# A change to a kernel

A Trainium2 kernel in Tile for eight cores. Each change is traced through the code before it is run; then its result is given, and at the end why.

## The inputs

From the reference program:

~~~python
kernel_name = 'mk_decoder_preln_d1_seqx_r8_0d26a7'
~~~

The reference program's inputs, by name, type and shape, before any split over the cores:

~~~text
x: bfloat16 [4, 256, 256]
ctx_1024: bfloat16 [4, 256, 128]
L0_attn_q_w: bfloat16 [256, 256]
L0_attn_q_b: bfloat16 [256]
L0_attn_k_w: bfloat16 [256, 256]
L0_attn_k_b: bfloat16 [256]
L0_attn_v_w: bfloat16 [256, 256]
L0_attn_v_b: bfloat16 [256]
L0_attn_o_w: bfloat16 [256, 256]
L0_attn_o_b: bfloat16 [256]
L0_xattn_Wq: bfloat16 [128, 128]
L0_xattn_bq: bfloat16 [128]
L0_xattn_Wk: bfloat16 [128, 128]
L0_xattn_bk: bfloat16 [128]
L0_ffn_W1: bfloat16 [1024, 256]
L0_ffn_W2: bfloat16 [256, 1024]
L0_ffn_W3: bfloat16 [1024, 256]
~~~

## The kernel

This version passes the check below.

~~~python
import ml_dtypes
import numpy as np
import concourse.bass as bass
from concourse import mybir
BF = mybir.dt.bfloat16
F32 = mybir.dt.float32
ALU = mybir.AluOpType
ACT = mybir.ActivationFunctionType
AX = mybir.AxisListType
ENG = mybir.EngineType
CORES = ("core_a", "core_b", "hbm")
def input_shard_spec():
    return {
        "x": (("core_a", "core_b"), None, None),
        "ctx_1024": (("core_a", "core_b"), None, None),
        "L0_ffn_W1": (CORES, None),
        "L0_ffn_W3": (CORES, None),
        "L0_ffn_W2": (CORES, None),
    }
def _hadamard(n):
    h = np.ones((1, 1), np.float32)
    while h.shape[0] < n:
        h = np.block([[h, h], [h, -h]])
    return h
def _signs():
    h8 = _hadamard(8)
    s = np.zeros((32, 4, 2, 8, 32), np.float32)
    for d in range(32):
        for jj in range(4):
            for jl in range(2):
                s[d, jj, jl, :, d] = h8[:, 2 * jj + jl]
    return s.reshape(128, 512)
def kernel(tc, ins, outs):
    nc = tc.nc
    out = outs[0]
    bf = ml_dtypes.bfloat16
    c1_np = np.concatenate([np.eye(128), np.kron(np.eye(8), np.ones((16, 16)))], axis=1).astype(bf)
    c2_np = np.concatenate([_hadamard(128) / 32.0, _signs()], axis=1).astype(bf)
    c3_np = np.zeros((128, 2, 257), np.float32)
    for m in range(2):
        c3_np[:, m, m * 128 : (m + 1) * 128] = np.eye(128)
    c3_np[:, :, 0:256] -= 1.0 / 256
    c3_np[:, :, 256] = 1.0 / 256
    c1_dram = nc.inline_tensor(c1_np, name="c1")
    c2_dram = nc.inline_tensor(c2_np, name="c2")
    c3_dram = nc.inline_tensor(c3_np.astype(bf), name="c3")
    V, S, T, G = nc.vector, nc.scalar, nc.tensor, nc.gpsimd
    def row(ap):
        return ap.rearrange("(a d) -> a d", a=1)
    with (
        tc.sbuf_pool(name="sb", bufs=1) as sb,
        tc.psum_pool(name="pm", bufs=4) as p_m,
        tc.psum_pool(name="pw", bufs=2) as p_w,
        tc.psum_pool(name="pe", bufs=1) as p_e,
        tc.psum_pool(name="pf", bufs=1) as p_f,
        tc.manual_schedule(engines={ENG.PE, ENG.Activation, ENG.DVE, ENG.Pool}),
    ):
        def ps(pool, shape, dtype=F32):
            return pool.tile(shape, dtype, name="bank", tag="bank")
        def tile(name, shape, dtype=BF):
            return sb.tile(shape, dtype, name=name)
        w13a = tile("w13a", [128, 8, 2, 2, 128])
        w2a = tile("w2a", [128, 8, 256])
        every = tile("every", [128, 8, 256])
        xb = tile("xb", [128, 2, 256])
        wkT = tile("wkT", [128, 2, 256])
        wvT = tile("wvT", [128, 2, 256])
        wqT = tile("wqT", [128, 2, 256])
        won = tile("won", [128, 2, 256])
        wqn = tile("wqn", [128, 2, 256])
        c1 = tile("c1s", [128, 256])
        c2 = tile("c2s", [128, 640])
        cx = tile("cx", [128, 2, 128])
        wxq = tile("wxq", [128, 128])
        wxk = tile("wxk", [128, 128])
        cI = tile("cI", [128, 2, 257])
        w13s = tile("w13s", [128, 2, 2, 128])
        w2n = tile("w2n", [128, 256])
        SP = nc.sync
        half = T.snap(T.partition_id() % 2)
        SP.dma_start(out=xb[:], in_=ins["x"][0].rearrange("(h p) d -> p h d", p=128))
        S.dma_start(out=c1[:], in_=c1_dram[:, :])
        SP.dma_start(out=cx[:], in_=ins["ctx_1024"][0].rearrange("(h p) c -> p h c", p=128))
        SP.dma_start_transpose(out=wkT[:], in_=ins["L0_attn_k_w"][:, :])
        SP.dma_start_transpose(out=wvT[:], in_=ins["L0_attn_v_w"][:, :])
        SP.dma_start_transpose(out=w13s[:, 0], in_=ins["L0_ffn_W1"][:, :])
        SP.dma_start_transpose(out=w13s[:, 1], in_=ins["L0_ffn_W3"][:, :])
        ident, mask = c1[:, 0:128], c1[:, 128:256]
        had, sgn = c2[:, 0:128], c2[:, 128:640].rearrange("p (l f) -> p l f", l=2)
        S.preload_act_table_set("natural_log_exp_and_others")
        S.dma_start(out=wqn[:], in_=ins["L0_attn_q_w"].rearrange("(c p) i -> p c i", p=128))
        dum = tile("dum", [128, 256])
        kb = tile("kb", [128, 256])
        vb = tile("vb", [128, 256])
        qb = tile("qb", [128, 256])
        ob = tile("ob", [128, 256])
        obcol = tile("obcol", [128, 2])
        nmean = tile("nmean", [128, 257])
        bq = tile("bq", [128, 1])
        ones2 = tile("ones2", [128, 128])
        vext = tile("vext", [128, 2, 2, 129])
        for z in (dum, kb, vb, qb, ob):
            V.memset(z[:], 0.0)
            if z is kb or z is qb:
                V.memset(z[0:2, :], 1.0)
        V.memset(ones2[:], 0.0)
        V.memset(ones2[0:2, :], 1.0)
        V.memset(nmean[:, 0:256], -1.0 / 256)
        V.memset(nmean[:, 256:257], 1.0 / 256)
        V.memset(vext[:, :, :, 128:129], 1.0)
        G.dma_start(out=wxq[:], in_=ins["L0_xattn_Wq"][:, :])
        G.dma_start(out=wxk[:], in_=ins["L0_xattn_Wk"][:, :])
        G.dma_start(out=bq[:], in_=ins["L0_xattn_bq"].rearrange("(d a) -> d a", a=1))
        G.dma_start(out=kb[0:1, :], in_=row(ins["L0_attn_k_b"]))
        G.dma_start(out=vb[0:1, :], in_=row(ins["L0_attn_v_b"]))
        G.dma_start(out=qb[0:1, :], in_=row(ins["L0_attn_q_b"]))
        G.dma_start(out=cI[:], in_=c3_dram[:, :, :])
        G.dma_start(out=won[:], in_=ins["L0_attn_o_w"].rearrange("(c p) i -> p c i", p=128))
        G.dma_start(out=obcol[:], in_=ins["L0_attn_o_b"].rearrange("(j d) -> d j", d=128))
        G.dma_start(out=ob[0:1, :], in_=row(ins["L0_attn_o_b"]))
        G.dma_start(out=w2n[:], in_=ins["L0_ffn_W2"].rearrange("d (j f) -> (d j) f", j=4))
        G.dma_start(out=c2[:], in_=c2_dram[:, :])
        pdum = ps(p_f, [128, 256])
        def warm(n):
            for _ in range(n):
                T.matmul(pdum[:], dum[:, 0:128], dum[:], start=True, stop=True)
        warm(10)
        st = tile("st", [128, 2, 6], F32)
        mv = tile("mv", [128, 2, 2], F32)
        rs = tile("rs", [128, 2], F32)
        xn = tile("xn", [128, 2, 256])
        xc = tile("xc", [128, 2, 257])
        xnT = tile("xnT", [128, 2, 2, 128])
        ctxT = tile("ctxT", [128, 256])
        mm_ = tile("mm", [128, 128])
        u_ = tile("u", [128, 1], F32)
        rT = tile("rT", [128, 256])
        woTc = tile("woTc", [128, 2, 257])
        kp = tile("kp", [128, 2, 256])
        ek = tile("ek", [128, 2, 256], F32)
        qp = tile("qp", [128, 2, 128])
        eq = tile("eq", [128, 2, 128], F32)
        ksum = tile("ksum", [128, 2], F32)
        mx = tile("mx", [128, 2], F32)
        sm = tile("sm", [128, 2], F32)
        pr = tile("pr", [128, 2, 256])
        dgs = tile("dgs", [128, 2, 257])
        aT = tile("aT", [128, 2, 257])
        def rstd1(h):
            S.activation(out=rs[:, h : h + 1], in_=mv[:, h, 1:2], func=ACT.Ln, bias=1e-5)
            S.activation(out=rs[:, h : h + 1], in_=rs[:, h : h + 1], func=ACT.Exp, scale=-0.5)
        def norm(h):
            V.tensor_scalar(
                out=xn[:, h, :], in0=xb[:, h, :], scalar1=mv[:, h, 0:1], scalar2=rs[:, h : h + 1],
                op0=ALU.subtract, op1=ALU.mult,
            )
        def center(h):
            V.tensor_scalar(out=xc[:, h, 0:256], in0=xb[:, h, :], scalar1=mv[:, h, 0:1], scalar2=None, op0=ALU.subtract)
        def t_x(h):
            p_ = ps(p_m, [128, 2, 128], BF)
            for c in range(2):
                T.transpose(p_[:, c, :], xn[:, h, c * 128 : (c + 1) * 128], ident)
            V.tensor_copy(out=xnT[:, h], in_=p_[:])
        for h in range(2):
            V.bn_stats(out=st[:, h, :], in_=xb[:, h, :])
            V.bn_aggr(out=mv[:, h, :], in_=st[:, h, :])
            rstd1(h)
        pcx = ps(p_w, [128, 256], BF)
        for h in range(2):
            T.transpose(pcx[:, h * 128 : (h + 1) * 128], cx[:, h, :], ident)
        pM = ps(p_e, [128, 129])
        T.matmul(pM[:, 0:128], wxq[:], wxk[:], start=True, stop=True)
        S.copy(out=ctxT[:], in_=pcx[:])
        S.copy(out=mm_[:], in_=pM[:, 0:128])
        pwq = ps(p_w, [128, 2, 256], BF)
        for c in range(2):
            for j in range(2):
                T.transpose(pwq[:, c, j * 128 : (j + 1) * 128], wqn[:, j, c * 128 : (c + 1) * 128], ident)
        S.copy(out=wqT[:], in_=pwq[:])
        norm(0)
        center(0)
        norm(1)
        t_x(0)
        center(1)
        t_x(1)
        V.tensor_copy(out=xc[:, :, 256], in_=mv[:, :, 0])
        def proj(p_, h, w, bias):
            for c in range(2):
                T.matmul(p_[:], xnT[:, h, c, :], w[:, c, :], start=(c == 0), stop=False)
            T.matmul(p_[:], ones2[:], bias[:], start=False, stop=True)
        def elu_relu(e, p):
            S.activation(out=e, in_=p, func=ACT.Relu, scale=-1.0, bias=1.0)
        def elu_exp(e):
            S.activation(out=e, in_=e, func=ACT.Exp, scale=-1.0)
        def elu_max(o, e, p):
            V.tensor_tensor(out=o, in0=e, in1=p, op=ALU.max)
        def v_out(h):
            S.copy(out=vext[:, h, :, 0:128], in_=pv[h][:].rearrange("p (c e) -> p c e", c=2))
        pk_ = [ps(p_m, [128, 256]) for _ in range(2)]
        pv = [ps(p_m, [128, 256]) for _ in range(2)]
        proj(pk_[0], 0, wkT, kb)
        proj(pk_[1], 1, wkT, kb)
        T.matmul(pM[:, 128:129], wxk[:], bq[:], start=True, stop=True)
        V.tensor_copy(out=u_[:], in_=pM[:, 128:129])
        pR = ps(p_w, [128, 256])
        T.matmul(pR[:], mm_[:], ctxT[:], start=True, stop=True)
        elu_relu(ek[:, 0, :], pk_[0][:])
        elu_exp(ek[:, 0, :])
        V.tensor_scalar(out=ek[:, 1, :], in0=pk_[1][:], scalar1=1.0, scalar2=None, op0=ALU.min)
        V.tensor_scalar(out=rT[:], in0=pR[:], scalar1=u_[:], scalar2=None, op0=ALU.add)
        proj(pv[0], 0, wvT, vb)
        proj(pv[1], 1, wvT, vb)
        pen = ps(p_e, [128, 2, 256])
        pq = ps(p_f, [128, 2, 128])
        xnTf = xnT[:].rearrange("p h c t -> p (h c t)")
        for j in range(2):
            T.matmul(pq[:, j, :], qb[:, j * 128 : (j + 1) * 128], ones2[:], start=True, stop=False)
            for c in range(2):
                T.matmul(
                    pq[:, j, :], wqT[:, c, j * 128 : (j + 1) * 128], xnTf[:, bass.ds(half * 256 + c * 128, 128)],
                    start=False, stop=(c == 1),
                )
        for m in range(2):
            T.matmul(pen[:, m, :], rT[:, m * 128 : (m + 1) * 128], ctxT[:], start=True, stop=True)
        S.activation(out=ek[:, 1, :], in_=ek[:, 1, :], func=ACT.Exp, bias=-1.0)
        v_out(0)
        v_out(1)
        elu_max(kp[:, 0, :], ek[:, 0, :], pk_[0][:])
        elu_max(kp[:, 1, :], ek[:, 1, :], pk_[1][:])
        elu_relu(eq[:], pq[:])
        elu_exp(eq[:])
        def rowmax(m):
            V.tensor_reduce(out=mx[:, m : m + 1], in_=pen[:, m, :], axis=AX.X, op=ALU.max, negate=True)
        def softmax_exp(m):
            S.activation(out=pr[:, m, :], in_=pen[:, m, :], func=ACT.Exp, bias=mx[:, m : m + 1], accum_out=sm[:, m : m + 1])
        cc_ctx = tc.collective(
            replica_groups=[list(range(8))], shared_outs=[w13a[:], w2a[:], every[:]], sems=6
        )
        cc = cc_ctx.__enter__()
        inc13 = cc.remote_dma_broadcast_einops(
            w13a[:].rearrange("p r w c h -> p r (w c h)"), w13s[:].rearrange("p w c h -> p (w c h)"),
            remote_sem=cc.sems[0], repeat="R p f -> S p R f",
        )
        kvbd = tile("kvbd", [128, 2, 128])
        kz = tile("kz", [128, 2, 128])
        an = tile("an", [128, 2, 128])
        rz = tile("rz", [128, 2, 128], F32)
        w2u = tile("w2u", [128, 256])
        w2s = tile("w2s", [128, 256])
        pk = ps(p_m, [128, 2, 129])
        for c in range(2):
            for h in range(2):
                T.matmul(pk[:, c, :], kp[:, h, c * 128 : (c + 1) * 128], vext[:, h, c, :], start=(h == 0), stop=(h == 1))
        rowmax(0)
        V.tensor_copy(out=ksum[:], in_=pk[:, :, 128])
        for c in range(2):
            S.activation(out=kz[:, c, :], in_=mask, func=ACT.Copy, scale=ksum[:, c : c + 1])
        rowmax(1)
        softmax_exp(0)
        elu_max(qp[:], eq[:], pq[:])
        V.tensor_tensor(out=kvbd[:], in0=pk[:, :, 0:128], in1=mask.unsqueeze(1).to_broadcast([128, 2, 128]), op=ALU.mult)
        pwo = [ps(p_w, [128, 257]) for _ in range(2)]
        for c in range(2):
            for j in range(2):
                T.matmul(pwo[c][:], won[:, j, c * 128 : (c + 1) * 128], cI[:, j, :], start=(j == 0), stop=(j == 1))
        xcf = xc[:].rearrange("p h d -> p (h d)")
        p1 = ps(p_m, [128, 257])
        for c in range(2):
            T.matmul(p1[:], obcol[:, c : c + 1].to_broadcast([128, 128]), nmean[:], start=(c == 0), stop=False)
        T.matmul(p1[:], ident, xcf[:, bass.ds(half * 257, 257)], start=False, stop=False)
        T.matmul(p1[:, 0:256], ones2[:], ob[:], start=False, stop=False)
        pz = ps(p_m, [128, 2, 128])
        for c in range(2):
            T.matmul(pz[:, c, :], kz[:, c, :], qp[:, c, :], start=True, stop=True)
        for c in range(2):
            S.activation(out=rz[:, c, :], in_=pz[:, c, :], func=ACT.Ln, bias=1e-6)
        for c in range(2):
            S.activation(out=rz[:, c, :], in_=rz[:, c, :], func=ACT.Exp, scale=-1.0)
        softmax_exp(1)
        for c in range(2):
            V.tensor_copy(out=woTc[:, c, :], in_=pwo[c][:])
        pa = ps(p_m, [128, 2, 128])
        for c in range(2):
            T.matmul(pa[:, c, :], kvbd[:, c, :], qp[:, c, :], start=True, stop=True)
        p1T = ps(p_m, [128, 2, 128])
        for j in range(2):
            T.matmul(p1T[:, j, :], xcf[:, bass.ds(half * 257 + j * 128, 128)], ident, start=(j == 0), stop=False)
            T.matmul(p1T[:, j, :], ob[:, j * 128 : (j + 1) * 128], ones2[:], start=False, stop=False)
            for c in range(2):
                T.matmul(p1T[:, j, :], nmean[:, 0:128], obcol[:, c : c + 1].to_broadcast([128, 128]), start=False, stop=False)
        for c in range(2):
            V.tensor_tensor(out=an[:, c, :], in0=pa[:, c, :], in1=rz[:, c, :], op=ALU.mult)
        V.reciprocal(out=sm[:], in_=sm[:])
        for m in range(2):
            V.tensor_scalar(out=dgs[:, m, :], in0=cI[:, m, :], scalar1=sm[:, m : m + 1], scalar2=None, op0=ALU.mult)
        for c in range(2):
            T.matmul(p1[:], an[:, c, :], woTc[:, c, :], start=False, stop=(c == 1))
        for c in range(2):
            for j in range(2):
                T.matmul(p1T[:, j, :], woTc[:, c, j * 128 : (j + 1) * 128], an[:, c, :], start=False, stop=(j == 1 and c == 1))
        pat = []
        for n in range(2):
            pat.append(ps((p_e, p_w)[n], [128, 257]))
            for m in range(2):
                T.matmul(pat[n][:], pr[:, m, n * 128 : (n + 1) * 128], dgs[:, m, :], start=(m == 0), stop=(m == 1))
        pu = ps(p_w, [128, 256])
        for l in range(2):
            T.matmul(pu[:], w2n[:, l * 128 : (l + 1) * 128], sgn[:, l, :], start=(l == 0), stop=(l == 1))
        x1T = tile("x1T", [128, 2, 128])
        x1 = tile("x1", [128, 257], F32)
        st2 = tile("st2", [128, 6], F32)
        mv2 = tile("mv2", [128, 2], F32)
        rs2 = tile("rs2", [128, 1], F32)
        m2 = tile("m2", [128, 1], F32)
        S.copy(out=x1T[:], in_=p1T[:])
        S.copy(out=aT[:, 0, :], in_=pat[0][:])
        V.bn_stats(out=st2[:], in_=p1[:, 0:256])
        V.tensor_copy(out=aT[:, 1, :], in_=pat[1][:])
        V.bn_aggr(out=mv2[:], in_=st2[:])
        S.activation(out=rs2[:], in_=mv2[:, 1:2], func=ACT.Ln, bias=1e-5)
        S.activation(out=rs2[:], in_=rs2[:], func=ACT.Exp, scale=-0.5)
        V.tensor_copy(out=x1[:], in_=p1[:])
        S.copy(out=w2u[:], in_=pu[:])
        py = ps(p_m, [128, 257])
        for c in range(2):
            T.matmul(py[:], x1T[:, c, :], aT[:, c, :], start=(c == 0), stop=(c == 1))
        pv2 = ps(p_w, [128, 256])
        T.matmul(pv2[:], had, w2u[:], start=True, stop=True)
        S.copy(out=w2s[:], in_=pv2[:])
        inc2 = cc.remote_dma_broadcast_einops(w2a[:], w2s[:], remote_sem=cc.sems[1], repeat="R p f -> S p R f")
        x2 = tile("x2", [128, 256])
        x2r = tile("x2r", [128, 256], F32)
        V.scalar_tensor_tensor(out=x2[:], in0=py[:, 0:256], scalar=rs2[:], in1=x1[:, 0:256], op0=ALU.mult, op1=ALU.add)
        st3 = tile("st3", [128, 6], F32)
        mv3 = tile("mv3", [128, 2], F32)
        rs3 = tile("rs3", [128, 1], F32)
        rs3b = tile("rs3b", [128, 1])
        x2T = tile("x2T", [128, 2, 128])
        x3T = tile("x3T", [128, 2, 128])
        p3 = ps(p_e, [128, 2, 128], BF)
        for c in range(2):
            T.transpose(p3[:, c, :], x2[:, c * 128 : (c + 1) * 128], ident)
        S.copy(out=x2T[:], in_=p3[:])
        V.bn_stats(out=st3[:], in_=x2[:])
        V.bn_aggr(out=mv3[:], in_=st3[:])
        S.activation(out=rs3[:], in_=mv3[:, 1:2], func=ACT.Ln, bias=1e-5)
        S.activation(out=rs3b[:], in_=rs3[:], func=ACT.Exp, scale=-0.5)
        S.preload_act_table_set("silu_and_others")
        V.scalar_tensor_tensor(out=m2[:], in0=py[:, 256:257], scalar=rs2[:], in1=x1[:, 256:257], op0=ALU.mult, op1=ALU.add)
        V.tensor_scalar(out=x2r[:], in0=x2[:], scalar1=m2[:], scalar2=None, op0=ALU.add)
        cc.wait_inc(cc.sems[0], inc13, acquire=[w13a[:]])
        cc.wait_inc(cc.sems[1], inc2, acquire=[w2a[:]])
        gs = tile("gs", [128, 8, 128])
        hT = tile("hT", [128, 8, 128])
        def up(dst, w, j, src):
            for c in range(2):
                T.matmul(dst, w13a[:, j, w, c, :], src[:, c, :], start=(c == 0), stop=(c == 1))
        pl = [ps(p_w, [128, 4, 128]) for _ in range(2)]
        for j in range(3):
            up(pl[j // 4][:, j % 4, :], 1, j, x2T)
        prs = ps(p_e, [128, 128])
        T.matmul(prs[:], rs3b[:].to_broadcast([128, 128]), ident, start=True, stop=True)
        V.tensor_tensor(out=x3T[:], in0=x2T[:], in1=prs[:].unsqueeze(1).to_broadcast([128, 2, 128]), op=ALU.mult)
        V.tensor_copy(out=rs3[:], in_=rs3b[:])
        for j in range(3, 8):
            up(pl[j // 4][:, j % 4, :], 1, j, x2T)
        ls = tile("ls", [128, 6, 128])
        V.tensor_copy(out=ls[:, 0:4, :], in_=pl[0][:])
        V.tensor_copy(out=ls[:, 4:6, :], in_=pl[1][:, 0:2, :])
        pf = ps(p_f, [128, 256])
        def down(j):
            T.matmul(
                pf[:].rearrange("p (r d) -> p r d", r=8), hT[:, j, :], w2a[:, :, j * 32 : (j + 1) * 32],
                start=(j == 0), stop=(j == 7),
            )
        for b, n in ((0, 2), (2, 2), (4, 2), (6, 1), (7, 1)):
            pg = ps(p_m if b < 7 else p_e, [128, n, 128])
            for i in range(n):
                up(pg[:, i, :], 0, b + i, x3T)
            S.activation(out=gs[:, b : b + n, :], in_=pg[:], func=ACT.Silu)
            V.tensor_tensor(
                out=hT[:, b : b + n, :], in0=ls[:, b : b + n, :] if b < 6 else pl[1][:, b - 4 : b - 4 + n, :],
                in1=gs[:, b : b + n, :], op=ALU.mult,
            )
        for j in range(8):
            down(j)
        xf = tile("xf", [128, 256])
        V.scalar_tensor_tensor(out=xf[:], in0=pf[:], scalar=rs3[:], in1=x2r[:], op0=ALU.mult, op1=ALU.add)
        pieces = [slice(0, 16), slice(16, 48), slice(48, 96), slice(96, 128)]
        incs = [
            cc.remote_dma_broadcast_einops(every[p], xf[p], remote_sem=cc.sems[2 + k], repeat="R p f -> S p R f")
            for k, p in enumerate(pieces)
        ]
        for k, p in enumerate(pieces):
            cc.wait_inc(cc.sems[2 + k], incs[k], acquire=[every[p]])
        cc_ctx.__exit__(None, None, None)
        for k, p in enumerate(pieces):
            SP.dma_start(out=out.rearrange("b (h p) d -> p (b h) d", p=128)[p], in_=every[p])
~~~

## The check

Each version is built for the chip and then run in the instruction-level simulator with its race detector on. The run must end, and the outputs must be finite and agree with the reference within bounds. A version can fail by a data race, a semaphore race, a deadlock, NaN or inf, wrong values, a read of memory that it has not written, or a refusal by the build. The simulator fills memory that was never written with NaN and refuses most reads of bytes that still belong to an earlier tile. Tile gives a tile its slot at its first write; tiles of one tag take their slots in the order in which the code first writes them, while other ready work may be reordered; a deadlock over slots is found when the kernel is built. The race detector takes semaphore waits and drains, with what follows from them, as order. Queue order serves between TensorE's matmuls and transposes, except in the row-tile case below; on another engine it does not order a compute instruction's write after an earlier compute instruction's read, whatever the distance. It also counts as data races, when nothing orders them, two engines on one PSUM bank and 32-partition quadrant, reads included; two matmuls from different row tiles of one tiling mode into one bank and quadrant; and two Pool instructions in which different Q7 cores both read or both write the same 16 partitions, the cores being counted from each operand's start partition. A wait on an engine's compute instruction covers its earlier compute instructions. Most reads of SBUF or PSUM bytes last written under another tensor's name are refused, padding included.

## Change 1, to the kernel above

~~~diff
--- before.py
+++ after.py
@@ -160,6 +160,8 @@
             p_ = ps(p_m, [128, 2, 128], BF)
             for c in range(2):
                 T.transpose(p_[:, c, :], xn[:, h, c * 128 : (c + 1) * 128], ident)
+            return p_
+        def t_out(h, p_):
             V.tensor_copy(out=xnT[:, h], in_=p_[:])
         for h in range(2):
             V.bn_stats(out=st[:, h, :], in_=xb[:, h, :])
@@ -172,17 +174,18 @@
         T.matmul(pM[:, 0:128], wxq[:], wxk[:], start=True, stop=True)
         S.copy(out=ctxT[:], in_=pcx[:])
         S.copy(out=mm_[:], in_=pM[:, 0:128])
+        norm(0)
+        center(0)
+        norm(1)
+        ptx0 = t_x(0)
         pwq = ps(p_w, [128, 2, 256], BF)
         for c in range(2):
             for j in range(2):
                 T.transpose(pwq[:, c, j * 128 : (j + 1) * 128], wqn[:, j, c * 128 : (c + 1) * 128], ident)
         S.copy(out=wqT[:], in_=pwq[:])
-        norm(0)
-        center(0)
-        norm(1)
-        t_x(0)
+        t_out(0, ptx0)
         center(1)
-        t_x(1)
+        t_out(1, t_x(1))
         V.tensor_copy(out=xc[:, :, 256], in_=mv[:, :, 0])
         def proj(p_, h, w, bias):
             for c in range(2):
@@ -247,22 +250,24 @@
         rz = tile("rz", [128, 2, 128], F32)
         w2u = tile("w2u", [128, 256])
         w2s = tile("w2s", [128, 256])
+        pwo = [ps(p_w, [128, 257]) for _ in range(2)]
+        for c in range(2):
+            for j in range(2):
+                T.matmul(pwo[c][:], won[:, j, c * 128 : (c + 1) * 128], cI[:, j, :], start=(j == 0), stop=(j == 1))
         pk = ps(p_m, [128, 2, 129])
         for c in range(2):
             for h in range(2):
                 T.matmul(pk[:, c, :], kp[:, h, c * 128 : (c + 1) * 128], vext[:, h, c, :], start=(h == 0), stop=(h == 1))
         rowmax(0)
-        V.tensor_copy(out=ksum[:], in_=pk[:, :, 128])
-        for c in range(2):
-            S.activation(out=kz[:, c, :], in_=mask, func=ACT.Copy, scale=ksum[:, c : c + 1])
         rowmax(1)
+        for c in range(2):
+            V.tensor_scalar(out=kz[:, c, :], in0=mask, scalar1=pk[:, c, 128:129], scalar2=None, op0=ALU.mult)
+        S.copy(out=woTc[:, 0, :], in_=pwo[0][:])
         softmax_exp(0)
+        softmax_exp(1)
         elu_max(qp[:], eq[:], pq[:])
         V.tensor_tensor(out=kvbd[:], in0=pk[:, :, 0:128], in1=mask.unsqueeze(1).to_broadcast([128, 2, 128]), op=ALU.mult)
-        pwo = [ps(p_w, [128, 257]) for _ in range(2)]
-        for c in range(2):
-            for j in range(2):
-                T.matmul(pwo[c][:], won[:, j, c * 128 : (c + 1) * 128], cI[:, j, :], start=(j == 0), stop=(j == 1))
+        V.tensor_copy(out=woTc[:, 1, :], in_=pwo[1][:])
         xcf = xc[:].rearrange("p h d -> p (h d)")
         p1 = ps(p_m, [128, 257])
         for c in range(2):
@@ -276,9 +281,6 @@
             S.activation(out=rz[:, c, :], in_=pz[:, c, :], func=ACT.Ln, bias=1e-6)
         for c in range(2):
             S.activation(out=rz[:, c, :], in_=rz[:, c, :], func=ACT.Exp, scale=-1.0)
-        softmax_exp(1)
-        for c in range(2):
-            V.tensor_copy(out=woTc[:, c, :], in_=pwo[c][:])
         pa = ps(p_m, [128, 2, 128])
         for c in range(2):
             T.matmul(pa[:, c, :], kvbd[:, c, :], qp[:, c, :], start=True, stop=True)
@@ -288,21 +290,21 @@
             T.matmul(p1T[:, j, :], ob[:, j * 128 : (j + 1) * 128], ones2[:], start=False, stop=False)
             for c in range(2):
                 T.matmul(p1T[:, j, :], nmean[:, 0:128], obcol[:, c : c + 1].to_broadcast([128, 128]), start=False, stop=False)
-        for c in range(2):
-            V.tensor_tensor(out=an[:, c, :], in0=pa[:, c, :], in1=rz[:, c, :], op=ALU.mult)
         V.reciprocal(out=sm[:], in_=sm[:])
         for m in range(2):
             V.tensor_scalar(out=dgs[:, m, :], in0=cI[:, m, :], scalar1=sm[:, m : m + 1], scalar2=None, op0=ALU.mult)
         for c in range(2):
-            T.matmul(p1[:], an[:, c, :], woTc[:, c, :], start=False, stop=(c == 1))
-        for c in range(2):
-            for j in range(2):
-                T.matmul(p1T[:, j, :], woTc[:, c, j * 128 : (j + 1) * 128], an[:, c, :], start=False, stop=(j == 1 and c == 1))
+            V.tensor_tensor(out=an[:, c, :], in0=pa[:, c, :], in1=rz[:, c, :], op=ALU.mult)
         pat = []
         for n in range(2):
             pat.append(ps((p_e, p_w)[n], [128, 257]))
             for m in range(2):
                 T.matmul(pat[n][:], pr[:, m, n * 128 : (n + 1) * 128], dgs[:, m, :], start=(m == 0), stop=(m == 1))
+        for c in range(2):
+            T.matmul(p1[:], an[:, c, :], woTc[:, c, :], start=False, stop=(c == 1))
+        for c in range(2):
+            for j in range(2):
+                T.matmul(p1T[:, j, :], woTc[:, c, j * 128 : (j + 1) * 128], an[:, c, :], start=False, stop=(j == 1 and c == 1))
         pu = ps(p_w, [128, 256])
         for l in range(2):
             T.matmul(pu[:], w2n[:, l * 128 : (l + 1) * 128], sgn[:, l, :], start=(l == 0), stop=(l == 1))
@@ -312,10 +314,10 @@
         mv2 = tile("mv2", [128, 2], F32)
         rs2 = tile("rs2", [128, 1], F32)
         m2 = tile("m2", [128, 1], F32)
+        for n in range(2):
+            S.copy(out=aT[:, n, :], in_=pat[n][:])
+        V.bn_stats(out=st2[:], in_=p1[:, 0:256])
         S.copy(out=x1T[:], in_=p1T[:])
-        S.copy(out=aT[:, 0, :], in_=pat[0][:])
-        V.bn_stats(out=st2[:], in_=p1[:, 0:256])
-        V.tensor_copy(out=aT[:, 1, :], in_=pat[1][:])
         V.bn_aggr(out=mv2[:], in_=st2[:])
         S.activation(out=rs2[:], in_=mv2[:, 1:2], func=ACT.Ln, bias=1e-5)
         S.activation(out=rs2[:], in_=rs2[:], func=ACT.Exp, scale=-0.5)
@@ -340,14 +342,14 @@
         p3 = ps(p_e, [128, 2, 128], BF)
         for c in range(2):
             T.transpose(p3[:, c, :], x2[:, c * 128 : (c + 1) * 128], ident)
+        S.activation(out=x2r[:], in_=x2[:], func=ACT.Identity, bias=m2[:])
         S.copy(out=x2T[:], in_=p3[:])
+        V.scalar_tensor_tensor(out=m2[:], in0=py[:, 256:257], scalar=rs2[:], in1=x1[:, 256:257], op0=ALU.mult, op1=ALU.add)
         V.bn_stats(out=st3[:], in_=x2[:])
         V.bn_aggr(out=mv3[:], in_=st3[:])
         S.activation(out=rs3[:], in_=mv3[:, 1:2], func=ACT.Ln, bias=1e-5)
         S.activation(out=rs3b[:], in_=rs3[:], func=ACT.Exp, scale=-0.5)
         S.preload_act_table_set("silu_and_others")
-        V.scalar_tensor_tensor(out=m2[:], in0=py[:, 256:257], scalar=rs2[:], in1=x1[:, 256:257], op0=ALU.mult, op1=ALU.add)
-        V.tensor_scalar(out=x2r[:], in0=x2[:], scalar1=m2[:], scalar2=None, op0=ALU.add)
         cc.wait_inc(cc.sems[0], inc13, acquire=[w13a[:]])
         cc.wait_inc(cc.sems[1], inc2, acquire=[w2a[:]])
         gs = tile("gs", [128, 8, 128])
@@ -361,7 +363,6 @@
         prs = ps(p_e, [128, 128])
         T.matmul(prs[:], rs3b[:].to_broadcast([128, 128]), ident, start=True, stop=True)
         V.tensor_tensor(out=x3T[:], in0=x2T[:], in1=prs[:].unsqueeze(1).to_broadcast([128, 2, 128]), op=ALU.mult)
-        V.tensor_copy(out=rs3[:], in_=rs3b[:])
         for j in range(3, 8):
             up(pl[j // 4][:, j % 4, :], 1, j, x2T)
         ls = tile("ls", [128, 6, 128])
@@ -385,7 +386,7 @@
         for j in range(8):
             down(j)
         xf = tile("xf", [128, 256])
-        V.scalar_tensor_tensor(out=xf[:], in0=pf[:], scalar=rs3[:], in1=x2r[:], op0=ALU.mult, op1=ALU.add)
+        V.scalar_tensor_tensor(out=xf[:], in0=pf[:], scalar=rs3b[:], in1=x2r[:], op0=ALU.mult, op1=ALU.add)
         pieces = [slice(0, 16), slice(16, 48), slice(48, 96), slice(96, 128)]
         incs = [
             cc.remote_dma_broadcast_einops(every[p], xf[p], remote_sem=cc.sems[2 + k], repeat="R p f -> S p R f")
~~~

### Trace

1. The hunks, in the diff's order.
- `t_x` now returns its p_m bank, and `t_out` evacuates it into `xnT`.
- `norm(0)`, `center(0)`, `norm(1)` and the first x transposes move ahead of `pwq` (p_w).
- The `pwo` matmuls (two p_w banks) move ahead of `pk`. `kz` is made on VectorE with a scalar read from `pk`, and `ksum` loses its write. `woTc[:, 0]` goes to ScalarE, and `softmax_exp(1)` is issued earlier.
- The old `softmax_exp(1)` and `woTc` copies are removed.
- `an` moves after `dgs`, and the `pat` matmuls move ahead of the ones that close `p1` and `p1T`.
- Both `aT` copies go to ScalarE, ahead of `x1T`.
- `x2r` moves to ScalarE with `bias=m2[:]`. The write of `m2` now stands after it, and the old pair of lines is gone.
- The copy of `rs3b` back into `rs3` is removed. The final operation takes `scalar=rs3b[:]`.

2. Can the split transposes starve p_m or p_w? The p_m first writes run x0, x1, `pk_[0]`, `pk_[1]`, `pv[0]`, `pv[1]`. The x0 bank is written by TensorE and read by `t_out(0, ptx0)`; `pv[0]` is the fifth tile and comes after that copy. On p_w, `pcx` is first and `pwq` second, so both slots are free at their writes. `norm(0)` needs `rs`, which `rstd1` wrote in the earlier loop. TensorE never waits on a later instruction here. No cycle forms.

3. The p_w order after the change is `pcx`, `pwq`, `pR`, `pwo[0]`, `pwo[1]`, `pat[1]`, `pu`, `pv2`, `pl[0]`, `pl[1]`. With two slots:
- `pwo[0]` needs `pwq` released, which `S.copy(out=wqT[:], in_=pwq[:])` does earlier.
- `pwo[1]` needs `pR` released, by the `rT` operation, also earlier.
- `pat[1]` needs `pwo[0]`, whose reader `S.copy(out=woTc[:, 0, :], in_=pwo[0][:])` precedes it.
- `pu` needs `pwo[1]`, read by `V.tensor_copy(out=woTc[:, 1, :], ...)`, which also precedes.
- `pv2` needs `pat[1]`, read by the second `aT` copy, and that copy waits only for the `pat` matmuls.

Each release is issued before the claimant and depends on nothing after it, so the rotation closes.

4. For p_m, the seventh to twelfth tiles are `pk`, `p1`, `pz`, `pa`, `p1T`, `py`. `pk` reuses `pk_[0]` after `elu_max(kp[:, 0, :], ...)`. `p1T`, the eleventh, reuses `pk`, whose last readers are the `kz` and `kvbd` operations on VectorE. Both precede `p1T`, and neither waits for it. `py`, the twelfth, can take the slot of `pz`, whose readers, the Ln activations into `rz`, come before it. For p_e, `pat[0]` follows `pen`; the last read of `pen` is `softmax_exp(1)`, now earlier than before. `p3` follows `pat[0]` after the first `aT` copy. The single-slot pool therefore advances too.

5. Is `scalar1=pk[:, c, 128:129]` legal? It is a [128, 1] fp32 operand in PSUM, beside `mask` in SBUF. The Trainium skill's PSUM page limits VectorE to one PSUM tensor input and excludes pointer scalars from the count. Here there is no PSUM tensor input at all. Column 128 of each `pk[:, c]` comes from the `vext` ones column, after both h matmuls. `ksum` has no reader left in the printed lines, so its missing write is harmless.

6. Do the moved softmax and the reordered matmuls touch partial sums? `rowmax(0)` and `rowmax(1)` write `mx[:, 0]` and `mx[:, 1]` before `softmax_exp(0)` and `softmax_exp(1)`. Those write `sm` and `pr` before `V.reciprocal`, `dgs` and `pat`. `p1` stays open while the `pat` groups start, but `pat[0]` is in p_e and `pat[1]` in p_w. Their `first_mm` clears bits in other banks only. The closing matmuls of `p1` still read `an` and both halves of `woTc`, all written earlier. The sums survive.

7. For the `aT` copies, the loop runs n=0 and n=1 and covers both 257-column rows. `x1T` follows on the same queue, and `py` reads all three after their writes. `bn_stats` is on VectorE and reads `p1`, another bank. Nothing conflicts.

8. Who writes `m2` before the new `x2r`? The only writer printed is:
`V.scalar_tensor_tensor(out=m2[:], in0=py[:, 256:257], scalar=rs2[:], in1=x1[:, 256:257], op0=ALU.mult, op1=ALU.add)`
It now stands two lines below:
`S.activation(out=x2r[:], in_=x2[:], func=ACT.Identity, bias=m2[:])`
The `m2` tile is created once, with its own name in a bufs=1 pool, in straight-line code. No earlier trip, memset or DMA fills it. Removal of the old pair leaves no second writer.

Could the scheduler put the VectorE write first? Tile derives dependences from the traced order. The activation is traced first, so the later write is a write after that read, and must follow it. The reversal is thus fixed rather than a race: at the activation, all 128 partitions of `m2` have no writer. Since a tile receives its slot at its first write, the read refers to a tile that has none yet. If an address were supplied anyway, the bytes would be the NaN fill.

9. Would that value reach the output? `x2r` is `in1` of the last `xf` operation, so every element of `xf` would be NaN. `x2` itself is written by VectorE earlier, so the other operand is sound.

10. `scalar=rs3b[:]` is a bf16 [128, 1] pointer scalar beside fp32 streams. The Vector engine page says it can be read at its own dtype. `rs3b` is written by the Exp long before. The removed copy gave `rs3` the same rounded value, so the numbers do not move.

11. Weighing: slot rotation, PSUM groups and the new operands hold. The reversed pair on `m2` is certain on every schedule. The expected failure is the read of the unwritten `m2` bias, refused as such before any NaN comparison of outputs. A less likely form is that the tile without a slot shows up as a scheduling failure, or that the fill is reported as NaN.

Verdict before the run: it reads memory that it has not written, or goes out of bounds (chance of passing: 2 in 100).

### Result

The version read memory that it had not written, or went out of bounds.

~~~text
concourse.bass_interp.WorkerFailure: Worker process crashed during simulation: 1 (exit code 1), 2 (exit code 1), 3 (exit code 1), 4 (exit code 1), 5 (exit code 1), 6 (exit code 1), 7 (exit code 1), 8 (exit code 1)
Worker 1 raised RuntimeError: Attempt to read data for sbuf tensor m2_360 (id: 64) accessed memory that's uninitialized
(The other workers' errors are in this exception's `raised`, and on stderr.)
~~~

## Trying a fix

Step 8 of the trace found this fault. The message's tensor m2_360 is the `m2` tile, and the refused read is the `bias=m2[:]` operand of the moved `x2r` activation. Worker 1 names it, and all eight workers crashed. A repair has to put the only writer of `m2` ahead of that activation.

~~~diff
--- before.py
+++ after.py
@@ -343,11 +343,11 @@
         for c in range(2):
             T.transpose(p3[:, c, :], x2[:, c * 128 : (c + 1) * 128], ident)
-        S.activation(out=x2r[:], in_=x2[:], func=ACT.Identity, bias=m2[:])
         S.copy(out=x2T[:], in_=p3[:])
-        V.scalar_tensor_tensor(out=m2[:], in0=py[:, 256:257], scalar=rs2[:], in1=x1[:, 256:257], op0=ALU.mult, op1=ALU.add)
         V.bn_stats(out=st3[:], in_=x2[:])
         V.bn_aggr(out=mv3[:], in_=st3[:])
+        V.scalar_tensor_tensor(out=m2[:], in0=py[:, 256:257], scalar=rs2[:], in1=x1[:, 256:257], op0=ALU.mult, op1=ALU.add)
         S.activation(out=rs3[:], in_=mv3[:, 1:2], func=ACT.Ln, bias=1e-5)
         S.activation(out=rs3b[:], in_=rs3[:], func=ACT.Exp, scale=-0.5)
+        S.activation(out=x2r[:], in_=x2[:], func=ACT.Identity, bias=m2[:])
         S.preload_act_table_set("silu_and_others")
         cc.wait_inc(cc.sems[0], inc13, acquire=[w13a[:]])
~~~

The write of `m2` now precedes the ScalarE read, so the bias holds the value from `py` and `x1`, and `x2r` stays on ScalarE. Both operands of the activation are complete, and no tile or bank is added. The remaining risk is a second fault hidden behind the first, such as the table set for Identity. The trace found the slot orders and the PSUM pointer scalar of `kz` sound, so a pass is likely. Chance of passing: 88 in 100.

The patched version passed the check.

The pass confirms that `m2` is now written before its reader, and the PSUM scalar of `kz` and the slot orders passed with it. No hunk was tested alone, and the patched version was not run on a chip. It cures the fault. It gives up the change's place for `x2r` ahead of the `x2T` copy and for `m2` ahead of `bn_stats`; the `m2` line could instead stand directly after the `x2` line.

## Why change 1 failed

The rule is the check's own: most reads of SBUF bytes never written are refused, and the bias of an activation is among them. Tile takes dependences from the order in which the code issues accesses, so a write issued after the read cannot serve it. Before the change, the `m2` line stood directly above the `x2r` line.

A chip would be harmed too (not run): per the Trainium skill's ScalarE page the bias is added to every input element, so leftover SBUF bytes would enter `x2r`, then `xf` and the output.

The trace in hindsight. The forecast was right, and step 8 decided it. Recounted: the p_w list of ten tiles, and `p1T` as eleventh and `py` as twelfth in p_m, all as stated. Step 8's remark that the tile has no slot yet, and step 11's alternatives, were guesses about the form of the failure; the message settles them as an uninitialized read at simulation, so the build did not object. The patched version keeps the moved transposes, the `pwo` order, the PSUM scalar for `kz` and the bf16 `rs3b` scalar, and it passed the check with them together. Step 9's NaN in the output was not observed, since the simulation stopped at the read. No second fault showed.

To carry over. When a change moves a consumer to another engine or swaps it with its producer, find the line that first writes each operand, bias and scalar operands included, and confirm that it is issued above the read; Tile orders what the code issues and does not restore the intended order.
